# Pacing of the Pool gathers between consecutive field duos during the start-up stretch

A Trainium2 kernel in raw Bass, reviewed for correctness before it was run.

## The reference

~~~python
import numpy as np
import jax
import jax.numpy as jnp
def _softmax(x, axis=-1):
    return jax.nn.softmax(x, axis=axis)
def _gelu(x):
    return jax.nn.gelu(x, approximate=True)
def _silu(x):
    return jax.nn.silu(x)
def _sigmoid(x):
    return jax.nn.sigmoid(x)
def _layernorm(x, axis=-1, eps=1e-05):
    m = jnp.mean(x, axis=axis, keepdims=True)
    v = jnp.var(x, axis=axis, keepdims=True)
    return (x - m) / jnp.sqrt(v + eps)
def _scatter_add(tgt, idx, src, axis=0):
    return tgt.at[idx].add(src)
def _segment_sum(src, seg, n):
    return jax.ops.segment_sum(src, seg, n)
kernel_name = 'mk_dlrm_tower_d1_rec_r8_851d7a'
def setup_inputs(seed: int=0):
    np.random.seed(seed)
    _w = jnp.asarray
    def _rec_inputs():
        import jax
        import jax.numpy as jnp
        _tk = jax.random.key(seed)
        dense_ctx = jax.random.normal(jax.random.fold_in(_tk, 190), (2048, 16), jnp.float32)
        ids = jnp.stack([jax.random.randint(jax.random.fold_in(_tk, 200 + f), (2048,), 0, v, jnp.int32) for f, v in enumerate([1000, 12500, 1250, 1250, 125000, 12500, 12500, 1000, 125000, 12500, 1000, 1000, 1000, 125000, 1000, 1250, 1250, 12500, 1000, 1250, 1000, 1000, 1250, 12500, 1250, 12500, 12500, 1000, 1250, 1000, 1000, 1000, 1000, 1000, 1000, 1000, 1000, 1000, 1000, 1000])], axis=1)
        tbl_0 = 0.05 * jax.random.normal(jax.random.fold_in(_tk, 500 + 0), (1000, 64), jnp.float32)
        tbl_1 = 0.05 * jax.random.normal(jax.random.fold_in(_tk, 500 + 1), (12500, 64), jnp.float32)
        tbl_2 = 0.05 * jax.random.normal(jax.random.fold_in(_tk, 500 + 2), (1250, 64), jnp.float32)
        tbl_3 = 0.05 * jax.random.normal(jax.random.fold_in(_tk, 500 + 3), (1250, 64), jnp.float32)
        tbl_4 = 0.05 * jax.random.normal(jax.random.fold_in(_tk, 500 + 4), (125000, 64), jnp.float32)
        tbl_5 = 0.05 * jax.random.normal(jax.random.fold_in(_tk, 500 + 5), (12500, 64), jnp.float32)
        tbl_6 = 0.05 * jax.random.normal(jax.random.fold_in(_tk, 500 + 6), (12500, 64), jnp.float32)
        tbl_7 = 0.05 * jax.random.normal(jax.random.fold_in(_tk, 500 + 7), (1000, 64), jnp.float32)
        tbl_8 = 0.05 * jax.random.normal(jax.random.fold_in(_tk, 500 + 8), (125000, 64), jnp.float32)
        tbl_9 = 0.05 * jax.random.normal(jax.random.fold_in(_tk, 500 + 9), (12500, 64), jnp.float32)
        tbl_10 = 0.05 * jax.random.normal(jax.random.fold_in(_tk, 500 + 10), (1000, 64), jnp.float32)
        tbl_11 = 0.05 * jax.random.normal(jax.random.fold_in(_tk, 500 + 11), (1000, 64), jnp.float32)
        tbl_12 = 0.05 * jax.random.normal(jax.random.fold_in(_tk, 500 + 12), (1000, 64), jnp.float32)
        tbl_13 = 0.05 * jax.random.normal(jax.random.fold_in(_tk, 500 + 13), (125000, 64), jnp.float32)
        tbl_14 = 0.05 * jax.random.normal(jax.random.fold_in(_tk, 500 + 14), (1000, 64), jnp.float32)
        tbl_15 = 0.05 * jax.random.normal(jax.random.fold_in(_tk, 500 + 15), (1250, 64), jnp.float32)
        tbl_16 = 0.05 * jax.random.normal(jax.random.fold_in(_tk, 500 + 16), (1250, 64), jnp.float32)
        tbl_17 = 0.05 * jax.random.normal(jax.random.fold_in(_tk, 500 + 17), (12500, 64), jnp.float32)
        tbl_18 = 0.05 * jax.random.normal(jax.random.fold_in(_tk, 500 + 18), (1000, 64), jnp.float32)
        tbl_19 = 0.05 * jax.random.normal(jax.random.fold_in(_tk, 500 + 19), (1250, 64), jnp.float32)
        tbl_20 = 0.05 * jax.random.normal(jax.random.fold_in(_tk, 500 + 20), (1000, 64), jnp.float32)
        tbl_21 = 0.05 * jax.random.normal(jax.random.fold_in(_tk, 500 + 21), (1000, 64), jnp.float32)
        tbl_22 = 0.05 * jax.random.normal(jax.random.fold_in(_tk, 500 + 22), (1250, 64), jnp.float32)
        tbl_23 = 0.05 * jax.random.normal(jax.random.fold_in(_tk, 500 + 23), (12500, 64), jnp.float32)
        tbl_24 = 0.05 * jax.random.normal(jax.random.fold_in(_tk, 500 + 24), (1250, 64), jnp.float32)
        tbl_25 = 0.05 * jax.random.normal(jax.random.fold_in(_tk, 500 + 25), (12500, 64), jnp.float32)
        tbl_26 = 0.05 * jax.random.normal(jax.random.fold_in(_tk, 500 + 26), (12500, 64), jnp.float32)
        tbl_27 = 0.05 * jax.random.normal(jax.random.fold_in(_tk, 500 + 27), (1000, 64), jnp.float32)
        tbl_28 = 0.05 * jax.random.normal(jax.random.fold_in(_tk, 500 + 28), (1250, 64), jnp.float32)
        tbl_29 = 0.05 * jax.random.normal(jax.random.fold_in(_tk, 500 + 29), (1000, 64), jnp.float32)
        tbl_30 = 0.05 * jax.random.normal(jax.random.fold_in(_tk, 500 + 30), (1000, 64), jnp.float32)
        tbl_31 = 0.05 * jax.random.normal(jax.random.fold_in(_tk, 500 + 31), (1000, 64), jnp.float32)
        tbl_32 = 0.05 * jax.random.normal(jax.random.fold_in(_tk, 500 + 32), (1000, 64), jnp.float32)
        tbl_33 = 0.05 * jax.random.normal(jax.random.fold_in(_tk, 500 + 33), (1000, 64), jnp.float32)
        tbl_34 = 0.05 * jax.random.normal(jax.random.fold_in(_tk, 500 + 34), (1000, 64), jnp.float32)
        tbl_35 = 0.05 * jax.random.normal(jax.random.fold_in(_tk, 500 + 35), (1000, 64), jnp.float32)
        tbl_36 = 0.05 * jax.random.normal(jax.random.fold_in(_tk, 500 + 36), (1000, 64), jnp.float32)
        tbl_37 = 0.05 * jax.random.normal(jax.random.fold_in(_tk, 500 + 37), (1000, 64), jnp.float32)
        tbl_38 = 0.05 * jax.random.normal(jax.random.fold_in(_tk, 500 + 38), (1000, 64), jnp.float32)
        tbl_39 = 0.05 * jax.random.normal(jax.random.fold_in(_tk, 500 + 39), (1000, 64), jnp.float32)
        _rk = jax.random.fold_in(_tk, 7)
        W_top1 = 0.0354441 * jax.random.normal(jax.random.fold_in(_tk, 801), (796, 512), jnp.float32)
        W_top2 = 0.0441942 * jax.random.normal(jax.random.fold_in(_tk, 802), (512, 256), jnp.float32)
        W_top3 = 0.0625 * jax.random.normal(jax.random.fold_in(_tk, 803), (256, 1), jnp.float32)
        b_top1 = jnp.zeros((512,), jnp.float32)
        b_top2 = jnp.zeros((256,), jnp.float32)
        return (dense_ctx, ids, tbl_0, tbl_1, tbl_2, tbl_3, tbl_4, tbl_5, tbl_6, tbl_7, tbl_8, tbl_9, tbl_10, tbl_11, tbl_12, tbl_13, tbl_14, tbl_15, tbl_16, tbl_17, tbl_18, tbl_19, tbl_20, tbl_21, tbl_22, tbl_23, tbl_24, tbl_25, tbl_26, tbl_27, tbl_28, tbl_29, tbl_30, tbl_31, tbl_32, tbl_33, tbl_34, tbl_35, tbl_36, tbl_37, tbl_38, tbl_39, W_top1, b_top1, W_top2, b_top2, W_top3)
    dense_ctx, ids, tbl_0, tbl_1, tbl_2, tbl_3, tbl_4, tbl_5, tbl_6, tbl_7, tbl_8, tbl_9, tbl_10, tbl_11, tbl_12, tbl_13, tbl_14, tbl_15, tbl_16, tbl_17, tbl_18, tbl_19, tbl_20, tbl_21, tbl_22, tbl_23, tbl_24, tbl_25, tbl_26, tbl_27, tbl_28, tbl_29, tbl_30, tbl_31, tbl_32, tbl_33, tbl_34, tbl_35, tbl_36, tbl_37, tbl_38, tbl_39, W_top1, b_top1, W_top2, b_top2, W_top3 = _rec_inputs()
    def _L0_rec_setup():
        import jax, jax.numpy as jnp
        import numpy as np
        B, N, E = (1024, 40, 64)
        P = N * (N - 1) // 2
        def _pair_indices(n):
            row, col = ([], [])
            for i in range(n - 1):
                for j in range(i + 1, n):
                    row.append(i)
                    col.append(j)
            return (np.asarray(row), np.asarray(col))
        key = jax.random.key(seed)
        k1, k2 = jax.random.split(key)
        inputs = jax.random.normal(k1, (B, N, E), dtype=jnp.float32)
        std = float(np.sqrt(2.0 / (E + E)))
        param = jax.random.normal(k2, (E, P, E), dtype=jnp.float32) * std
        return {'inputs': inputs, 'param': param}
    _L0_rec_all = _L0_rec_setup()
    _L0_rec_in = {k: v for k, v in _L0_rec_all.items() if k in ('param',)}
    del _L0_rec_all
    return {'dense_ctx': dense_ctx, 'ids': ids, 'tbl_0': tbl_0, 'tbl_1': tbl_1, 'tbl_2': tbl_2, 'tbl_3': tbl_3, 'tbl_4': tbl_4, 'tbl_5': tbl_5, 'tbl_6': tbl_6, 'tbl_7': tbl_7, 'tbl_8': tbl_8, 'tbl_9': tbl_9, 'tbl_10': tbl_10, 'tbl_11': tbl_11, 'tbl_12': tbl_12, 'tbl_13': tbl_13, 'tbl_14': tbl_14, 'tbl_15': tbl_15, 'tbl_16': tbl_16, 'tbl_17': tbl_17, 'tbl_18': tbl_18, 'tbl_19': tbl_19, 'tbl_20': tbl_20, 'tbl_21': tbl_21, 'tbl_22': tbl_22, 'tbl_23': tbl_23, 'tbl_24': tbl_24, 'tbl_25': tbl_25, 'tbl_26': tbl_26, 'tbl_27': tbl_27, 'tbl_28': tbl_28, 'tbl_29': tbl_29, 'tbl_30': tbl_30, 'tbl_31': tbl_31, 'tbl_32': tbl_32, 'tbl_33': tbl_33, 'tbl_34': tbl_34, 'tbl_35': tbl_35, 'tbl_36': tbl_36, 'tbl_37': tbl_37, 'tbl_38': tbl_38, 'tbl_39': tbl_39, 'W_top1': W_top1, 'b_top1': b_top1, 'W_top2': W_top2, 'b_top2': b_top2, 'W_top3': W_top3, 'L0_rec_param': _L0_rec_in['param']}
def reference(dense_ctx, ids, tbl_0, tbl_1, tbl_2, tbl_3, tbl_4, tbl_5, tbl_6, tbl_7, tbl_8, tbl_9, tbl_10, tbl_11, tbl_12, tbl_13, tbl_14, tbl_15, tbl_16, tbl_17, tbl_18, tbl_19, tbl_20, tbl_21, tbl_22, tbl_23, tbl_24, tbl_25, tbl_26, tbl_27, tbl_28, tbl_29, tbl_30, tbl_31, tbl_32, tbl_33, tbl_34, tbl_35, tbl_36, tbl_37, tbl_38, tbl_39, W_top1, b_top1, W_top2, b_top2, W_top3, L0_rec_param):
    import jax
    import jax.numpy as jnp
    def _L0_rec_ref(inputs, param):
        import jax, jax.numpy as jnp
        import numpy as np
        B, N, E = (1024, 40, 64)
        P = N * (N - 1) // 2
        def _pair_indices(n):
            row, col = ([], [])
            for i in range(n - 1):
                for j in range(i + 1, n):
                    row.append(i)
                    col.append(j)
            return (np.asarray(row), np.asarray(col))
        n = inputs.shape[1]
        rowidx, colidx = _pair_indices(n)
        p = inputs[:, rowidx]
        q = inputs[:, colidx]
        out = jnp.einsum('bie,fie,bif->bi', p, param, q)
        return out[:, None, :]
    e = jnp.stack([tbl_0[ids[:, 0]], tbl_1[ids[:, 1]], tbl_2[ids[:, 2]], tbl_3[ids[:, 3]], tbl_4[ids[:, 4]], tbl_5[ids[:, 5]], tbl_6[ids[:, 6]], tbl_7[ids[:, 7]], tbl_8[ids[:, 8]], tbl_9[ids[:, 9]], tbl_10[ids[:, 10]], tbl_11[ids[:, 11]], tbl_12[ids[:, 12]], tbl_13[ids[:, 13]], tbl_14[ids[:, 14]], tbl_15[ids[:, 15]], tbl_16[ids[:, 16]], tbl_17[ids[:, 17]], tbl_18[ids[:, 18]], tbl_19[ids[:, 19]], tbl_20[ids[:, 20]], tbl_21[ids[:, 21]], tbl_22[ids[:, 22]], tbl_23[ids[:, 23]], tbl_24[ids[:, 24]], tbl_25[ids[:, 25]], tbl_26[ids[:, 26]], tbl_27[ids[:, 27]], tbl_28[ids[:, 28]], tbl_29[ids[:, 29]], tbl_30[ids[:, 30]], tbl_31[ids[:, 31]], tbl_32[ids[:, 32]], tbl_33[ids[:, 33]], tbl_34[ids[:, 34]], tbl_35[ids[:, 35]], tbl_36[ids[:, 36]], tbl_37[ids[:, 37]], tbl_38[ids[:, 38]], tbl_39[ids[:, 39]]], axis=1)
    z = _L0_rec_ref(e, L0_rec_param)
    z = z.reshape(z.shape[0], -1)
    h = jnp.concatenate([z, dense_ctx], axis=1)
    h = jnp.maximum(h @ W_top1 + b_top1, 0.0)
    h = jnp.maximum(h @ W_top2 + b_top2, 0.0)
    y = h @ W_top3
    return y
_drawn_inputs = setup_inputs
def setup_inputs(seed=0):
    import zlib
    import numpy as np
    out = dict(_drawn_inputs(seed))
    spreads = {'b_top1': (0.0, 0.1), 'b_top2': (0.0, 0.1)}
    factors = {}
    for name, (base, spread) in spreads.items():
        noise = np.random.default_rng([zlib.crc32(name.encode()), seed]).standard_normal(out[name].shape)
        drawn = base * np.exp(spread * noise) if base else spread * noise
        out[name] = jnp.asarray(drawn.astype(out[name].dtype))
    for name, factor in factors.items():
        out[name] = (out[name] * factor).astype(out[name].dtype)
    return out
~~~

## The kernel before

This version passed the check below.

~~~python
from contextlib import ExitStack
from itertools import product
import concourse.bass as bass
import numpy as np
from concourse import mybir
F32 = mybir.dt.float32
I32 = mybir.dt.int32
ALU = mybir.AluOpType
ACT = mybir.ActivationFunctionType
AX = mybir.AxisListType
P = 128
FIELDS = 40
E = 64
B = 2048
CH = 512
NCH = B // CH
BT = CH // P
DENSE = 16
H1, H2 = 512, 256
DUOS = FIELDS // 2
ROWS = 8
ROW_DUOS = ROWS // 2
HALVES = 2
SECOND = 14
KEPT = HALVES * ROW_DUOS
BATCH = 4
SAMPLES = []
for _m in range(ROW_DUOS, DUOS):
    SAMPLES.append((_m, 0))
    if _m >= SECOND:
        SAMPLES.append((_m, 1))
FIELD_UNITS = []
for _m in range(1, DUOS):
    _from = ROW_DUOS * sum(1 for _x, _h in SAMPLES if _x == _m)
    FIELD_UNITS += [("full", _m, _k) for _k in range(_from, _m)]
    if _m % 2:
        FIELD_UNITS.append(("diag", _m - 1, _m))
NF = len(FIELD_UNITS) // BATCH
NS = len(SAMPLES)
DVE_SUMS = [1, 4, 7, 9, 12, 15, 18, 20]
ACT_SUMS = [i for i in range(NS) if i not in DVE_SUMS]
BATCHES = []
for _j in range(NF):
    BATCHES.append(("fields", _j))
    while _j and sum(1 for x, _ in BATCHES if x == "samples") * (NF - 2) < NS * _j - NS:
        BATCHES.append(("samples", sum(1 for x, _ in BATCHES if x == "samples")))
NB = len(BATCHES)
NU = BATCH * NB
AT = {x: n for n, x in enumerate(BATCHES)}
assert NU == 200 and NF * BATCH == len(FIELD_UNITS)
QUADS = BATCH // 2
SLOTS = 16
GROUP_BATCHES = SLOTS // QUADS
FGROUPS = -(-NF // GROUP_BATCHES)
SGROUPS = -(-NS * 2 * ROWS // P)
PER_GROUP = P // (2 * ROWS)
GROUPS = [("fields", 0), ("samples", 0), ("fields", 1), ("samples", 1), ("fields", 2), ("samples", 2), ("fields", 3)]
NG = len(GROUPS)
GROUP_NO = {x: n for n, x in enumerate(GROUPS)}
assert NG == FGROUPS + SGROUPS
DENSE_ROW = 2 * (NF * QUADS - (FGROUPS - 1) * SLOTS)
assert DENSE_ROW + DENSE <= 32
SUM_PLACES = 2
RING = 3
PROD = 6
DPROD = 5
APROD = 6
SLACK = 1
LAYER_BATCHES = (9, 14, 19, 24, 29, 35, 41)
RAW = 4
STAGE = 4
ZS = 9
TURN = 10
LEAD = 12
FLIGHT = 4
HASTY = 11
FIRST = {0: 0}
LAST = {}
for _b, (_kind, _x) in enumerate(BATCHES):
    for _i in range(BATCH):
        _u = BATCH * _b + _i
        _used = FIELD_UNITS[BATCH * _x + _i][1:] if _kind == "fields" else SAMPLES[_x][:1]
        for _d in _used:
            LAST[_d] = _u
        for _d in range(max(_used) + 1):
            FIRST.setdefault(_d, _u)
AUX_AT = {}
DUO_AT = {}
_at = -TURN
_early = min(FIRST[_d] - TURN * _d for _d in range(DUOS)) - LEAD
for _c in range(NCH):
    for _d in range(DUOS):
        _at = max(0, min(max(_at + TURN - 1, NU * _c + TURN * _d + _early), NU * _c + FIRST[_d]))
        DUO_AT[_c, _d] = _at
        AUX_AT.setdefault(_at, []).append(("duo", _c, _d))
def clear(at):
    return not any(at - 5 < x < at + 4 for x in AUX_AT)
LAYERS = [("h1", 0), ("h1", 1), ("h1", 2), ("h1", 3), ("h2", 0), ("h2", 1), ("y", 0)]
for _c in range(NCH - 1):
    for _b, (_x, _n) in zip(LAYER_BATCHES, LAYERS):
        _at = NU * (_c + 1) + BATCH * _b
        AUX_AT[next((u for u in range(_at, _at + 12) if clear(u)), _at)] = [(_x, _c, _n)]
SUM_AT = {}
for _c in range(NCH):
    for _b, (_kind, _x) in enumerate(BATCHES):
        if _kind == "fields":
            _next = BATCHES[(_b + 1) % NB][0]
            SUM_AT[NU * _c + BATCH * _b + (6 if _next == "samples" else 5)] = (_c, _x)
REDUCE_AT = {}
ROOM = {"h1": 5, "h2": 3}
_waiting = []
for _n in range(NCH * NU):
    _c, _u = divmod(_n, NU)
    _kind, _x = BATCHES[_u // BATCH]
    if _kind == "samples" and _x in DVE_SUMS:
        _waiting.append((_c, _x, _u % BATCH))
    _room = (_n in SUM_AT) + sum(ROOM.get(x[0], 0) for x in AUX_AT.get(_n + 1, ()))
    if _n == NCH * NU - 1 or len(_waiting) == DPROD:
        _room = max(_room, len(_waiting) if _n == NCH * NU - 1 else 1)
    for _ in range(min(_room, len(_waiting))):
        REDUCE_AT.setdefault(_n, []).append(_waiting.pop(0))
ACT_AT = {}
_at = 0
for _c in range(NCH):
    for _i in ACT_SUMS:
        for _t in range(BATCH):
            _at = max(_at + 3, 4 * (NB * _c + AT["samples", _i] + 1) + 2 * _t + SLACK)
            ACT_AT.setdefault(_at // 4, []).append((_c, _i, _t))
_last = {}
for _n, _sums in ACT_AT.items():
    for _c, _i, _t in _sums:
        _last[_c, _i // PER_GROUP] = max(_last.get((_c, _i // PER_GROUP), 0), BATCH * _n + 6)
for _n, _sums in REDUCE_AT.items():
    for _c, _i, _t in _sums:
        _last[_c, _i // PER_GROUP] = max(_last.get((_c, _i // PER_GROUP), 0), _n + 4)
for _c, _g in sorted(_last):
    if (_c, _g) != (NCH - 1, SGROUPS - 1):
        _at = _last[_c, _g]
        AUX_AT[next((u for u in range(_at, _at + 12) if clear(u)), _at)] = [("turn", _c, _g)]
AUX = [x for at in sorted(AUX_AT) for x in AUX_AT[at]]
AUX_NO = {x: n for n, x in enumerate(AUX)}
PLACE = {}
FREED = {}
_until = []
for _c in range(NCH):
    for _d in range(0, DUOS, 2):
        _free = [n for n, last in enumerate(_until) if last + RING + 1 < DUO_AT[_c, _d]]
        _n = _free[0] if _free else len(_until)
        FREED[_c, _d] = _until[_n] if _free else None
        _until[_n : _n + 1] = [NU * _c + max(LAST[_d], LAST[_d + 1])]
        PLACE[_c, _d], PLACE[_c, _d + 1] = 2 * _n, 2 * _n + 1
PLACES = 2 * len(_until)
def pair_index(r, c):
    return r * (2 * FIELDS - 1 - r) // 2 + c - r - 1
def fm_mlp_kernel(nc, dense_t, ids_t, tables, param_b, W1g, b1t, W2t, b2t, W3t, out):
    out_v = out.rearrange("(a n) o -> a (n o)", n=CH)
    with ExitStack() as ctx:
        def sb(name, shape, dt=F32):
            return ctx.enter_context(nc.sbuf_tensor(name, shape, dt))
        def sem(name):
            return ctx.enter_context(nc.semaphore(name))
        ident = sb("ident", [P, P])
        sel = sb("sel", [P, 62])
        idx = sb("idx", [P, NCH, FIELDS, BT], I32)
        kept = sb("kept", [P, 2, HALVES, BT, ROW_DUOS * P])
        stage = sb("stage", [P, STAGE, BT, P])
        emb = sb("emb", [P, PLACES, CH])
        raw = sb("raw", [P, RAW, BATCH * P])
        prod = sb("prod", [P, PROD, 2, CH])
        act_prod = sb("act_prod", [P, APROD, 2, CH])
        dve_prod = sb("dve_prod", [P, DPROD, 2, CH])
        sums = sb("sums", [P, BT, SUM_PLACES * P])
        z = sb("z", [P, ZS, CH])
        W1 = sb("W1", [P, NG, H1])
        W2 = sb("W2", [P, H1 // P, H2])
        W3 = sb("W3", [P, H2 // P])
        b1 = sb("b1", [P, H1 // P])
        b2 = sb("b2", [P, H2 // P])
        h1 = sb("h1", [P, H1 // P, CH])
        h2 = sb("h2", [P, H2 // P, CH])
        y_out = h1[0:1, 0, :]
        ring = ctx.enter_context(nc.psum_tensor("ring", [P, RING, 2, CH], F32))
        z_ps = ctx.enter_context(nc.psum_tensor("z_ps", [P, CH], F32))
        aux = ctx.enter_context(nc.psum_tensor("aux", [P, CH], F32))
        first_idx_loaded = sem("first_idx_loaded")
        idx_loaded = sem("idx_loaded")
        consts_loaded = sem("consts_loaded")
        consts_made = sem("consts_made")
        ident_zero = sem("ident_zero")
        sel_zero = sem("sel_zero")
        sums_zero = sem("sums_zero")
        pool_waited = sem("pool_waited")
        kept_gathered = [[sem(f"kept_gathered{i}_{j}") for j in range(KEPT)] for i in range(2)]
        stage_gathered = [sem(f"stage_gathered{i}") for i in range(STAGE)]
        raw_loaded = [sem(f"raw_loaded{i}") for i in range(RAW)]
        unit_ready = sem("unit_ready")
        prod_done = sem("prod_done")
        act_reduced = sem("act_reduced")
        dve_reduced = sem("dve_reduced")
        group_summed = sem("group_summed")
        z_saved = sem("z_saved")
        dense_loaded = sem("dense_loaded")
        aux_ready = sem("aux_ready")
        aux_saved = sem("aux_saved")
        tail_ready = sem("tail_ready")
        tail_saved = sem("tail_saved")
        stored = sem("stored")
        def staged(c, d):
            if d < KEPT:
                at = P * (d % ROW_DUOS)
                return kept[:, c % 2, d // ROW_DUOS, :, at : at + P], kept_gathered[c % 2][d], c // 2
            n = (DUOS - KEPT) * c + d - KEPT
            return stage[:, n % STAGE, :, :], stage_gathered[n % STAGE], n // STAGE
        def z_place(c, kind, g):
            return (NG * c + GROUP_NO[kind, g]) % ZS
        def z_tenant(c, kind, g):
            return (NG * c + GROUP_NO[kind, g] - ZS) // NG
        def sampled(c, i, t):
            by = DVE_SUMS if i in DVE_SUMS else ACT_SUMS
            return BT * (len(by) * c + by.index(i)) + t
        def group_end(c, by, g):
            return BT * (len(by) * c + sum(1 for i in by if i < PER_GROUP * (g + 1)))
        def sums_place(c, g):
            return P * ((SGROUPS * c + g) % SUM_PLACES)
        def sums_of(c, i):
            at = sums_place(c, i // PER_GROUP) + 2 * ROWS * (i % PER_GROUP)
            return slice(at, at + 2 * ROWS)
        def sums_tenant(c, i):
            return divmod(SGROUPS * c + i // PER_GROUP - SUM_PLACES, SGROUPS)
        block = ctx.enter_context(nc.Block())
        @block.sync
        def _(sp):
            def load_weights(n):
                if n >= RAW:
                    sp.wait_ge(unit_ready, BATCH * (n - RAW + 1))
                sp.dma_start(raw[:, n % RAW, :], param_b[n % NB]).then_inc(raw_loaded[n % RAW], 16)
            def load_dense(c):
                sp.wait_ge(z_saved, FGROUPS * (c + 1))
                sp.dma_start(
                    z[DENSE_ROW : DENSE_ROW + DENSE, z_place(c, "fields", FGROUPS - 1), :],
                    dense_t[:, CH * c : CH * c + CH],
                ).then_inc(dense_loaded, 16)
            sp.dma_start(idx[:, 0, :, :], ids_t[:, 0, :, :]).then_inc(first_idx_loaded, 16)
            for n in range(2):
                load_weights(n)
            sp.dma_start(idx[:, 1:, :, :], ids_t[:, 1:, :, :]).then_inc(idx_loaded, 16)
            for n in range(2, RAW):
                load_weights(n)
            sp.dma_start(b1[:], b1t).then_inc(consts_loaded, 16)
            sp.dma_start(b2[:], b2t).then_inc(consts_loaded, 16)
            sp.dma_start(W3[:], W3t).then_inc(consts_loaded, 16)
            sp.dma_start(W1[:], W1g).then_inc(consts_loaded, 16)
            sp.dma_start(W2[:], W2t).then_inc(consts_loaded, 16)
            for n in range(RAW, NCH * NB):
                load_weights(n)
                if n >= NB and n % NB == RAW + 1:
                    load_dense(n // NB - 1)
            load_dense(NCH - 1)
        @block.gpsimd
        def _(pool):
            pool.memset(ident[:], 0.0).then_inc(ident_zero, 1)
            pool.wait_ge(ident_zero, 1)
            pool.affine_select(
                out=ident[:], in_=ident[:], compare_op=ALU.not_equal, fill=1.0, base=0, pattern=[[-1, P]],
                channel_multiplier=1,
            ).then_inc(consts_made, 1)
            pool.wait_ge(first_idx_loaded, 16)
            pool.sem_inc(pool_waited, 1)
            for n in range(NCH * DUOS):
                c, d = divmod(n, DUOS)
                to, landed, times = staged(c, d)
                if n == DUOS:
                    pool.wait_ge(idx_loaded, 16)
                if d < KEPT:
                    if c >= 2:
                        pool.wait_ge(prod_done, NU * (c - 2) + BATCH * (AT["samples", NS - 1] + 1))
                else:
                    at = (DUOS - KEPT) * c + d - KEPT - STAGE
                    if at >= 0:
                        at = divmod(at, DUOS - KEPT)
                        pool.wait_ge(aux_ready, AUX_NO["duo", at[0], at[1] + KEPT] + 1)
                if n:
                    _, landed_last, times_last = staged((n - 1) // DUOS, (n - 1) % DUOS)
                    pool.wait_ge(landed_last, 16 * 2 * BT * (times_last + 1))
                    pool.sem_inc(pool_waited, 1)
                for i, (f, t) in enumerate(product((2 * d, 2 * d + 1), range(BT))):
                    if i == FLIGHT and n >= HASTY:
                        pool.wait_ge(landed, 16 * (2 * BT * times + FLIGHT))
                        pool.sem_inc(pool_waited, 1)
                    pool.indirect_dma_start(
                        to[:, t, E * (f % 2) : E * (f % 2) + E], None, tables[f],
                        bass.IndirectOffsetOnAxis(ap=idx[:, c, f, t : t + 1], axis=0),
                    ).then_inc(landed, 16)
        @block.scalar
        def _(act):
            def save_aux(kind, c, n):
                act.wait_ge(aux_ready, AUX_NO[kind, c, n] + 1)
                if kind == "duo":
                    if n % 2 == 0 and FREED[c, n] is not None:
                        act.wait_ge(prod_done, FREED[c, n] + 1)
                    act.activation(emb[:, PLACE[c, n], :], aux[:], ACT.Copy).then_inc(aux_saved, 1)
                elif kind == "turn":
                    if z_tenant(c, "samples", n) >= 0:
                        act.wait_ge(aux_ready, AUX_NO["h1", z_tenant(c, "samples", n), H1 // P - 1] + 1)
                    act.activation(z[:, z_place(c, "samples", n), :], aux[:], ACT.Copy).then_inc(aux_saved, 1)
                elif kind == "h1":
                    if (c, n) == (0, 0):
                        act.wait_ge(consts_loaded, 16 * 5)
                    elif n == 0:
                        act.wait_ge(stored, 16 * c)
                    act.activation(h1[:, n, :], aux[:], ACT.Relu, bias=b1[:, n : n + 1]).then_inc(aux_saved, 1)
                elif kind == "h2":
                    act.activation(h2[:, n, :], aux[:], ACT.Relu, bias=b2[:, n : n + 1]).then_inc(aux_saved, 1)
                else:
                    act.activation(y_out, aux[0:1, :], ACT.Copy).then_inc(aux_saved, 1)
                    act.wait_ge(aux_saved, AUX_NO[kind, c, n] + 1)
                    act.dma_start(out_v[c : c + 1, :], y_out).then_inc(stored, 16)
            def save_z(c, g):
                act.wait_ge(group_summed, FGROUPS * c + g + 1)
                if z_tenant(c, "fields", g) >= 0:
                    act.wait_ge(aux_ready, AUX_NO["h1", z_tenant(c, "fields", g), H1 // P - 1] + 1)
                act.activation(z[:, z_place(c, "fields", g), :], z_ps[:], ACT.Copy).then_inc(z_saved, 1)
            def reduce(c, i, t):
                tenant = sums_tenant(c, i)
                if tenant[0] < 0:
                    act.wait_ge(sums_zero, 1)
                else:
                    act.wait_ge(aux_ready, AUX_NO["turn", tenant[0], tenant[1]] + 1)
                act.wait_ge(prod_done, NU * c + BATCH * AT["samples", i] + t + 1)
                for j in range(2 * ROWS):
                    at = E * (j % ROWS)
                    part = act_prod[:, sampled(c, i, t) % APROD, j // ROWS, at : at + E]
                    at = sums_of(c, i).start + j
                    op = act.activation(part, part, ACT.Copy, accum_out=sums[:, t, at : at + 1])
                op.then_inc(act_reduced, 1)
            for n in range(NCH * NB):
                for x in ACT_AT.get(n, ()):
                    reduce(*x)
                for u in range(BATCH * n, BATCH * n + BATCH):
                    for kind, c, i in AUX_AT.get(u, ()):
                        save_aux(kind, c, i)
                    if u in SUM_AT:
                        c, j = SUM_AT[u]
                        if j % GROUP_BATCHES == GROUP_BATCHES - 1 or j == NF - 1:
                            save_z(c, j // GROUP_BATCHES)
            last = NCH - 1
            for n in range(NCH * NB, max(ACT_AT) + 1):
                for x in ACT_AT.get(n, ()):
                    reduce(*x)
            save_z(last, FGROUPS - 1)
            act.wait_ge(tail_ready, 1)
            act.wait_ge(stored, 16 * last)
            act.activation(z[:, z_place(last, "samples", SGROUPS - 1), :], aux[:], ACT.Copy).then_inc(tail_saved, 1)
            for m in range(H1 // P):
                act.wait_ge(tail_ready, 1 + m + 1)
                act.activation(h1[:, m, :], ring[:, m // 2, m % 2, :], ACT.Relu, bias=b1[:, m : m + 1]).then_inc(
                    tail_saved, 1
                )
            for m in range(H2 // P):
                act.wait_ge(tail_ready, 1 + H1 // P + m + 1)
                act.activation(h2[:, m, :], ring[:, 2, m, :], ACT.Relu, bias=b2[:, m : m + 1]).then_inc(tail_saved, 1)
            act.wait_ge(tail_ready, 1 + H1 // P + H2 // P + 1)
            act.activation(y_out, aux[0:1, :], ACT.Copy).then_inc(tail_saved, 1)
            act.wait_ge(tail_saved, 1 + H1 // P + H2 // P + 1)
            act.dma_start(out_v[last : last + 1, :], y_out).then_inc(stored, 16)
            act.wait_ge(stored, 16 * NCH)
        @block.vector
        def _(dve):
            def reduce(c, i, t):
                tenant = sums_tenant(c, i)
                if tenant[0] < 0:
                    dve.wait_ge(sums_zero, 1)
                else:
                    dve.wait_ge(aux_ready, AUX_NO["turn", tenant[0], tenant[1]] + 1)
                dve.wait_ge(prod_done, NU * c + BATCH * AT["samples", i] + t + 1)
                made = dve_prod[:, sampled(c, i, t) % DPROD, :, :].rearrange("p a (j e) -> p (a j) e", e=E)
                dve.tensor_reduce(sums[:, t, sums_of(c, i)], made, AX.X, ALU.add).then_inc(dve_reduced, 1)
            dve.memset(sums[:], 0.0).then_inc(sums_zero, 1)
            dve.memset(sel[:], 0.0).then_inc(sel_zero, 1)
            dve.wait_ge(sel_zero, 1)
            dve.memset(sel[0:E, 30:31], 1.0).then_inc(consts_made, 1)
            dve.memset(sel[E:P, 31:32], 1.0).then_inc(consts_made, 1)
            for n in range(NCH * NU):
                c, u = divmod(n, NU)
                kind, x = BATCHES[u // BATCH]
                t = u % BATCH
                dve.wait_ge(unit_ready, n + 1)
                if kind == "fields":
                    shape, m, k = FIELD_UNITS[BATCH * x + t]
                    if shape == "full":
                        by = emb[:, PLACE[c, k] : PLACE[c, k] + 1, :].to_broadcast([P, 2, CH])
                    else:
                        by = emb[:, PLACE[c, m] : PLACE[c, m] + 2, :]
                    to = prod[:, (BATCH * (NF * c + x) + t) % PROD, :, :]
                else:
                    by = kept[:, c % 2, SAMPLES[x][1], t : t + 1, :].to_broadcast([P, 2, CH])
                    made = sampled(c, x, t)
                    if x in ACT_SUMS:
                        if made >= APROD:
                            dve.wait_ge(act_reduced, made - APROD + 1)
                        to = act_prod[:, made % APROD, :, :]
                    else:
                        if made >= DPROD:
                            dve.wait_ge(dve_reduced, made - DPROD + 1)
                        to = dve_prod[:, made % DPROD, :, :]
                dve.tensor_tensor(to, ring[:, n % RING, :, :], by, ALU.mult).then_inc(prod_done, 1)
                for x in REDUCE_AT.get(n, ()):
                    reduce(*x)
        @block.tensor
        def _(pe):
            pe.wait_ge(consts_made, 3)
            def layer1(to, c, m, groups):
                for g in groups:
                    mm = pe.matmul(
                        to, W1[:, g, P * m : P * m + P], z[:, (NG * c + g) % ZS, :], start=(g == 0), stop=(g == NG - 1)
                    )
                return mm
            def layer2(to, m, groups):
                for g in groups:
                    mm = pe.matmul(
                        to, W2[:, g, P * m : P * m + P], h1[:, g, :], start=(g == 0), stop=(g == H1 // P - 1)
                    )
                return mm
            def layer3(to):
                for g in range(H2 // P):
                    mm = pe.matmul(to, W3[:, g : g + 1], h2[:, g, :], start=(g == 0), stop=(g == H2 // P - 1))
                return mm
            def turn_sums(c, g):
                pe.wait_ge(act_reduced, group_end(c, ACT_SUMS, g))
                pe.wait_ge(dve_reduced, group_end(c, DVE_SUMS, g))
                for t in range(BT):
                    mm = pe.transpose(aux[:, P * t : P * t + P], sums[:, t, sums_place(c, g) : sums_place(c, g) + P], ident[:])
                return mm
            def spare_bank(kind, c, n):
                no = AUX_NO[kind, c, n]
                if no:
                    pe.wait_ge(aux_saved, no)
                if kind == "duo":
                    source, landed, times = staged(c, n)
                    pe.wait_ge(landed, 16 * 2 * BT * (times + 1))
                    for t in range(BT):
                        mm = pe.transpose(aux[:, P * t : P * t + P], source[:, t, :], ident[:])
                elif kind == "turn":
                    mm = turn_sums(c, n)
                elif kind == "h1":
                    if n == 0:
                        pe.wait_ge(consts_loaded, 16 * 5)
                        pe.wait_ge(dense_loaded, 16 * (c + 1))
                    mm = layer1(aux[:], c, n, range(NG))
                elif kind == "h2":
                    mm = layer2(aux[:], n, range(H1 // P))
                else:
                    mm = layer3(aux[0:1, :])
                mm.then_inc(aux_ready, 1)
            def make_unit(n):
                c, u = divmod(n, NU)
                kind, x = BATCHES[u // BATCH]
                t = u % BATCH
                at = n // BATCH
                if t == 0:
                    pe.wait_ge(raw_loaded[at % RAW], 16 * (at // RAW + 1))
                newest = max([d for d in range(DUOS) if FIRST[d] == u], default=0)
                if newest:
                    pe.wait_ge(aux_saved, AUX_NO["duo", c, newest] + 1)
                if n >= RING:
                    pe.wait_ge(prod_done, n - RING + 1)
                if kind == "fields":
                    shape, m, k = FIELD_UNITS[BATCH * x + t]
                    odd = m if shape == "full" else k
                    w = raw[:, at % RAW, P * t : P * t + P]
                    pe.matmul(ring[:, n % RING, 0, :], w[0:E], emb[0:E, PLACE[c, m], :], start=True, stop=True)
                    pe.matmul(
                        ring[:, n % RING, 1, :], w[E:P], emb[E:P, PLACE[c, odd], :], start=True, stop=True
                    ).then_inc(unit_ready, 1)
                else:
                    columns = emb[:, PLACE[c, SAMPLES[x][0]], P * t : P * t + P]
                    pe.matmul(ring[:, n % RING, 0, :], columns[0:E], raw[0:E, at % RAW, :], start=True, stop=True)
                    pe.matmul(
                        ring[:, n % RING, 1, :], columns[E:P], raw[E:P, at % RAW, :], start=True, stop=True
                    ).then_inc(unit_ready, 1)
            def sum_batch(c, j):
                pe.wait_ge(prod_done, NU * c + BATCH * (AT["fields", j] + 1))
                g = j // GROUP_BATCHES
                if j % GROUP_BATCHES == 0 and c + g:
                    pe.wait_ge(z_saved, FGROUPS * c + g)
                for i in range(QUADS):
                    slot = (QUADS * j + i) % SLOTS
                    for q in range(4):
                        mm = pe.matmul(
                            z_ps[32 * q : 32 * q + 32, :], sel[:, 30 - 2 * slot : 62 - 2 * slot],
                            prod[:, (BATCH * (NF * c + j) + 2 * i + q // 2) % PROD, q % 2, :],
                            start=(slot == 0), stop=(slot == SLOTS - 1 or (j == NF - 1 and i == QUADS - 1)),
                        )
                if j % GROUP_BATCHES == GROUP_BATCHES - 1 or j == NF - 1:
                    mm.then_inc(group_summed, 1)
            for n in range(NCH * NU):
                for kind, c, i in AUX_AT.get(n, ()):
                    spare_bank(kind, c, i)
                make_unit(n)
                if n in SUM_AT:
                    sum_batch(*SUM_AT[n])
            last = NCH - 1
            sum_batch(last, NF - 1)
            pe.wait_ge(aux_saved, len(AUX))
            turn_sums(last, SGROUPS - 1).then_inc(tail_ready, 1)
            pe.wait_ge(z_saved, FGROUPS * NCH - 1)
            for m in range(H1 // P):
                layer1(ring[:, m // 2, m % 2, :], last, m, range(NG - 2))
            pe.wait_ge(tail_saved, 1)
            pe.wait_ge(dense_loaded, 16 * NCH)
            for m in range(H1 // P):
                layer1(ring[:, m // 2, m % 2, :], last, m, range(NG - 2, NG)).then_inc(tail_ready, 1)
            for m in range(H2 // P):
                if m == 0:
                    for g in range(H1 // P):
                        pe.wait_ge(tail_saved, 1 + g + 1)
                        mm = layer2(ring[:, 2, m, :], m, [g])
                else:
                    mm = layer2(ring[:, 2, m, :], m, range(H1 // P))
                mm.then_inc(tail_ready, 1)
            pe.wait_ge(tail_saved, 1 + H1 // P + H2 // P)
            layer3(aux[0:1, :]).then_inc(tail_ready, 1)
def kernel(**inputs):
    import concourse.bacc as bacc
    from concourse.bass_utils import run_bass_kernel_spmd
    nc = bacc.Bacc("TRN2", target_bir_lowering=False, num_devices=1)
    W = {k: np.asarray(v) for k, v in inputs.items()}
    param = W["L0_rec_param"]
    param_b = np.zeros((NB, 2, E, BATCH, 2, E), param.dtype)
    W1g = np.zeros((P, NG, H1), W["W_top1"].dtype)
    for b, (kind, x) in enumerate(BATCHES):
        for i, side in product(range(BATCH), range(2)):
            if kind == "samples":
                for h in range(2):
                    m, half = SAMPLES[x]
                    r, c = ROWS * half + 2 * i + h, 2 * m + side
                    param_b[b, side, :, i, h] = param[:, pair_index(r, c)]
                    g, row = divmod(2 * ROWS * x + ROWS * side + 2 * i + h, P)
                    W1g[row, GROUP_NO["samples", g]] = W["W_top1"][pair_index(r, c)]
                continue
            shape, m, k = FIELD_UNITS[BATCH * x + i]
            q, j = divmod(2 * (BATCH * x + i) + side, 4)
            g, slot = divmod(q, SLOTS)
            for h in range(2):
                row = 32 * j + 2 * slot + h
                if shape == "full":
                    r, c = 2 * k + h, 2 * m + side
                    param_b[b, side, :, i, h] = param[:, pair_index(r, c)]
                elif side == 0 and h == 1:
                    r, c = 2 * m, 2 * m + 1
                    param_b[b, side, :, i, h] = param[:, pair_index(r, c)].T
                elif side == 1 and h == 0:
                    r, c = 2 * k, 2 * k + 1
                    param_b[b, side, :, i, h] = param[:, pair_index(r, c)]
                else:
                    continue
                W1g[row, GROUP_NO["fields", g]] = W["W_top1"][pair_index(r, c)]
    W1g[DENSE_ROW : DENSE_ROW + DENSE, NG - 1] = W["W_top1"][-DENSE:]
    arrays = {
        "dense_t": np.ascontiguousarray(W["dense_ctx"].T),
        "ids_t": np.ascontiguousarray(W["ids"].reshape(NCH, BT, P, FIELDS).transpose(2, 0, 3, 1)),
        "param_b": param_b.reshape(NB, P, BATCH * P),
        "W1g": W1g,
        "b1t": np.ascontiguousarray(W["b_top1"].reshape(H1 // P, P).T),
        "W2t": np.ascontiguousarray(W["W_top2"].reshape(H1 // P, P, H2).transpose(1, 0, 2)),
        "b2t": np.ascontiguousarray(W["b_top2"].reshape(H2 // P, P).T),
        "W3t": np.ascontiguousarray(W["W_top3"].reshape(H2 // P, P).T),
    }
    for f in range(FIELDS):
        arrays[f"tbl_{f}"] = np.ascontiguousarray(W[f"tbl_{f}"])
    ap = {
        name: nc.dram_tensor(name, a.shape, mybir.dt.from_np(a.dtype), kind="ExternalInput").ap()
        for name, a in arrays.items()
    }
    out = nc.dram_tensor("out", (B, 1), F32, kind="ExternalOutput").ap()
    tables = [ap[f"tbl_{f}"] for f in range(FIELDS)]
    fm_mlp_kernel(
        nc, ap["dense_t"], ap["ids_t"], tables, ap["param_b"], ap["W1g"], ap["b1t"], ap["W2t"], ap["b2t"], ap["W3t"],
        out,
    )
    r = run_bass_kernel_spmd(nc, [arrays], core_ids=[0])
    return r.results[0]["out"]
~~~

## The change

Pool gathers the embedding rows of a duo with eight indirect DMAs, and before starting a duo it waited for all eight gathers of the previous one. For the first duos of the run, those below `HASTY`, the change lets Pool move on while one gather of the previous duo is still outstanding. Descriptor generation for the next duo then overlaps the tail of the last one, and the first units get their embeddings sooner. TensorE still waits for the full count of a duo before it transposes it.

~~~diff
--- before.py
+++ after.py
@@ -280,9 +280,10 @@
                         at = divmod(at, DUOS - KEPT)
                         pool.wait_ge(aux_ready, AUX_NO["duo", at[0], at[1] + KEPT] + 1)
                 if n:
                     _, landed_last, times_last = staged((n - 1) // DUOS, (n - 1) % DUOS)
-                    pool.wait_ge(landed_last, 16 * 2 * BT * (times_last + 1))
+                    left = 1 if n < HASTY else 0
+                    pool.wait_ge(landed_last, 16 * (2 * BT * (times_last + 1) - left))
                     pool.sem_inc(pool_waited, 1)
                 for i, (f, t) in enumerate(product((2 * d, 2 * d + 1), range(BT))):
                     if i == FLIGHT and n >= HASTY:
                         pool.wait_ge(landed, 16 * (2 * BT * times + FLIGHT))
~~~

## The check

The check is the build for the chip, then a run in the instruction-level simulator with its race detector on. The run must end, and the outputs must be finite and agree with the reference within bounds. The ways it can end:

A. it passes
B. a data race: two accesses to the same memory (SBUF, PSUM or DRAM) that nothing orders, a PSUM bank conflict among them
C. a semaphore race: a wait that different increments can meet, or an increment or clear that is not ordered with a wait and can change what the wait sees
D. deadlock or hang: instructions wait on each other for ever, whether the build finds the cycle, the simulator stops, or the run times out
E. NaN or inf turns up in an output or on the way
F. wrong values: finite, but they differ from the reference by more than the check allows
G. a read of memory that was never written or still holds another tile's data, or an access out of bounds
H. the build refuses the kernel: no space, an operand or instruction that the hardware rules do not allow, or a check of the builder such as low-precision accumulation
I. the chip stops the program with an error

## The review, before the run

Only one wait changes. For n = 1..10, Pool waits for `16 * (2 * BT * (times_last + 1) - left)`. With `BT` = 4, `times_last` = 0 and `left` = 1, that is 112 where it was 128. From n = 11 on, `left` is 0 and the wait is the full count.

**Which semaphores are involved.** Duos 0..7 of chunk 0 use `kept_gathered[0][0..7]`. Duos 8 and 9 use `stage_gathered[0]` and `stage_gathered[1]`. Each has eight gathers in flight, each with `.then_inc(landed, 16)`, so the total is 128. Below `HASTY` the mid-duo wait at `i == FLIGHT` is skipped, so Pool issues all eight without waiting on any of them.

**Data readers: safe.** PE reads a gathered duo only after `pe.wait_ge(landed, 16 * 2 * BT * (times + 1))`, which is 128. VectorE reads `kept` through units that follow that transpose. No reader relies on Pool's own wait.

**Reuse of destinations: safe.**
- Stage slots 0 and 1 are refilled by duos 12 and 13. Those first wait for `aux_ready` of duos 8 and 9, which follows PE's wait for 128.
- The `kept` slots of chunk 0 are refilled at c = 2, after a `prod_done` wait.
- The old increments have therefore all arrived before a new tenant adds to the same semaphore, and the counts 128·(times+1) stay exact.

**Hang: safe.** The threshold only drops, and 128 is always reached.

**Index data: safe.** `first_idx_loaded` still guards chunk 0, and `idx_loaded` is waited on at n = 20.

**Capacity.** No tensor changes size. If only the newest leftover is outstanding, nine gathers of 128 rows are in flight where there were eight. Nothing in the code bounds the leftovers more tightly, but ten extra small gathers at most are unlikely to exhaust the descriptor rings.

**Numerics, layouts and uninitialised reads.** The same instructions run on the same addresses. Nothing changes here.

**The semaphore itself: least trust.** At n = 1, eight DMAs are outstanding on `kept_gathered[0][0]` and nothing orders their completions. Pool waits for 112. Seven complete gathers meet that value, but any seven of the eight will do. So will a mixture of partial completions, because each gather's 16 comes from SDMA engines that finish independently. The Trainium skill's page "DMA: Bandwidth & Descriptors" says that completion is not ordered between DMAs, even on one engine and queue. It also says that an intermediate count does not tell which bytes have landed. The wait therefore has no definite set of increments behind it, and the eighth increment is unordered with it.

Every other DMA wait in this kernel is a full count of everything issued on that semaphore so far:
- `raw_loaded` has one semaphore per slot, and a slot is reloaded only after `unit_ready`.
- `first_idx_loaded` and `idx_loaded` are two separate semaphores.
- `consts_loaded` is waited on at all 16·5.
- The `FLIGHT` wait comes exactly when four gathers have been issued, and asks for all four.
- `stored` and `dense_loaded` have one transfer outstanding at a time.

The edited line is the only one that asks for a strict subset of the increments in flight. It does so first at n = 1, near the start of the run. That no data depends on the wait does not make it definite. A detector that checks whether a wait is met by a determined set of increments should report it.

The case for passing is that the detector may treat gathers on the one Pool queue as completing in order. It may also check only memory accesses, and those are all covered by PE's full waits. The outputs would then be identical.

Chances: A 22%, B 3%, C 70%, D 2%, E 0.5%, F 0.5%, G 0.5%, H 0.5%, I 1%.

Forecast: C.

## The result

The version failed with a semaphore race.

~~~text
SemaphoreRace: Pool (I-497) waits for semaphore $108 kept_gathered0_0 >= 112, which can be met by Pool (I-474) (incremented it to 16), Pool (I-477) (incremented it to 32), Pool (I-480) (incremented it to 48), Pool (I-483) (incremented it to 64), Pool (I-486) (incremented it to 80), Pool (I-489) (incremented it to 96), Pool (I-492) (incremented it to 112) and also by Pool (I-477) (incremented it to 32), Pool (I-480) (incremented it to 48), Pool (I-483) (incremented it to 64), Pool (I-486) (incremented it to 80), Pool (I-489) (incremented it to 96), Pool (I-492) (incremented it to 112), Pool (I-495) (incremented it to 128): on hardware the wait may pass after either.
~~~

## The repair

A later version passed the same check. Against the failing version:

~~~diff
--- before.py
+++ after.py
@@ -74,6 +74,7 @@
 LEAD = 12
 FLIGHT = 4
 HASTY = 11
+AHEAD = 1
 FIRST = {0: 0}
 LAST = {}
 for _b, (_kind, _x) in enumerate(BATCHES):
@@ -279,12 +280,11 @@
                     if at >= 0:
                         at = divmod(at, DUOS - KEPT)
                         pool.wait_ge(aux_ready, AUX_NO["duo", at[0], at[1] + KEPT] + 1)
-                if n:
-                    _, landed_last, times_last = staged((n - 1) // DUOS, (n - 1) % DUOS)
-                    left = 1 if n < HASTY else 0
-                    pool.wait_ge(landed_last, 16 * (2 * BT * (times_last + 1) - left))
-                    pool.sem_inc(pool_waited, 1)
                 for i, (f, t) in enumerate(product((2 * d, 2 * d + 1), range(BT))):
+                    if n and i == (AHEAD if n < HASTY else 0):
+                        _, landed_last, times_last = staged((n - 1) // DUOS, (n - 1) % DUOS)
+                        pool.wait_ge(landed_last, 16 * 2 * BT * (times_last + 1))
+                        pool.sem_inc(pool_waited, 1)
                     if i == FLIGHT and n >= HASTY:
                         pool.wait_ge(landed, 16 * (2 * BT * times + FLIGHT))
                         pool.sem_inc(pool_waited, 1)
~~~

## Which parts matter

Each of these was run through the same check:

- only the part of the repair at lines 77 to 77 (from `FIRST = {0: 0}`) of the failing version: failed with a semaphore race, as before

## Why

**The fault.** The failing lines are `left = 1 if n < HASTY else 0` and `pool.wait_ge(landed_last, 16 * (2 * BT * (times_last + 1) - left))`. At n = 1 they look back at duo 0, where `staged(0, 0)` gives `kept_gathered[0][0]` and `times_last` = 0. With `BT` = 4 the wait is 16 · (8 − 1) = 112.

By then Pool has issued all eight gathers of duo 0. The `FLIGHT` wait is skipped because n = 0 is below `HASTY`. Each gather carries `.then_inc(landed, 16)`, so 128 is on its way to that semaphore and 112 is a strict part of it.

**The message.** The semaphore is `kept_gathered0_0`, and the eight increments are Pool I-474 to I-495. On this semaphore only the n = 1 wait asks for 112, since its next tenant, duo 0 of chunk 2, raises the target to 256. So I-497 is the n = 1 wait.

The tool gives two ways to reach 112. One is the first seven gathers. The other is the second to the eighth, with I-474 still outstanding. Nothing in the code orders the completion of one gather of duo 0 against another, so the wait has no fixed meaning.

The same arithmetic holds for n = 2..10. Those waits are on `kept_gathered[0][1..7]`, `stage_gathered[0]` and `stage_gathered[1]`. The message names only the first, so whether the tool would report the others is not run.

**Why the other partial-looking wait is sound.** The `FLIGHT` wait asks for `16 * (2 * BT * times + FLIGHT)` after exactly four gathers of the current duo have been issued. Earlier tenants of the slot have already landed, so it asks for everything issued so far. The difference is between asking for all that is in flight and asking for some of it.

**The repair.** It deletes `left` and restores the full count, `16 * 2 * BT * (times_last + 1)`, which is 128 here. All eight increments are needed, so only one set can meet the wait.

The overlap now comes from where the wait stands. It sits inside the gather loop under `if n and i == (AHEAD if n < HASTY else 0):`. For n = 1..10, Pool issues the first gather of the new duo and then waits for the whole previous duo. From n = 11 on, the wait stands before the first gather, as it did before.

The early gather adds to the semaphore of duo n, which is never that of duo n − 1, so it cannot help to meet the wait. Its destination is also free: below n = 11 every slot has its first tenant, and the reuse waits above the loop begin later.

This is a cure and not only a silencing. The wait now says one definite thing, that the previous duo has landed.

**Which lines matter.** `AHEAD = 1` alone failed as before, because nothing reads it in that version. It only supplies the name that the second hunk uses. The cure lies in the second hunk: the full count removes the race, and the move into the loop keeps some overlap. The full count at the old position is the version before the change, which passed.

**Not settled.** No run shows whether the overlap gains time, or how many outstanding gathers the descriptor rings can take.

## On a chip

On a chip the wait could pass with up to 16 of the previous duo's 128 increments still to come, and which bytes those cover is not fixed, since the Trainium skill's page "DMA: Bandwidth & Descriptors" says an intermediate count does not tell which bytes have landed. By the code no wrong data would follow, because `pe.wait_ge(landed, 16 * 2 * BT * (times + 1))` still guards every read of a gathered duo; what is lost is a definite pacing of Pool's gathers. Whether the looser bound could overfill the Pool queue's descriptor space is not shown.

## The review in hindsight

The review forecast C and named the right wait. The deciding step was the count at n = 1: eight gathers in flight, 112 asked for, and "any seven of the eight will do". The tool's two sets are exactly that, one without the eighth gather and one without the first.

It also kept two questions apart. It showed that the data was safe through PE's full waits, and then judged the semaphore by itself: "That no data depends on the wait does not make it definite."

The comparison with the kernel's other DMA waits was useful. In particular it separated the `FLIGHT` wait, which asks for all that has been issued, from the edited line.

Its main case for passing was that the detector might take gathers on one Pool queue as completing in order. The message closes that off, because its second set leaves out the first gather, I-474. The review's talk of partial completions comes from the skill page; the message itself counts only whole steps of 16.

## What to carry to other kernels

When a change lowers a DMA wait below the full count, add up the increments already issued on that semaphore when the wait runs. If the target is less than that sum and nothing orders the completions, different sets can meet it, and it is a semaphore race even where no data depends on it. To let an engine run ahead, keep the full count and move the wait later, past some work that signals another semaphore, after checking that this work neither reads nor overwrites anything the wait was guarding. Otherwise place the wait at the point where only the counted transfers have been issued.
